# A change to a kernel

A Trainium2 kernel in Tile. Each change is traced through the code before it is run; then its result is given, and at the end why.

## The kernel

This version passes the check below. Parts that the changes do not touch are left out, as marked.

~~~python
from contextlib import ExitStack
import concourse.bass as bass
import concourse.tile as tile
from concourse import bass_utils, mybir
from concourse.masks import make_identity
from concourse._compat import with_exitstack
F32 = mybir.dt.float32
I32 = mybir.dt.int32
F32R = mybir.dt.float32r
BF = mybir.dt.bfloat16
AF = mybir.ActivationFunctionType
ALU = mybir.AluOpType
AX = mybir.AxisListType
PSUM = bass.MemoryType.PSUM
DRAM = bass.MemoryType.DRAM
NEG = -1.0e30
EPS = 1.0e-5
PT0, PT1, PT2 = (3, 3, 2)
TB, TF, TV = (-3.3, (1.02, 1.4, 2.1), 0.84)
TO = (2.3, 1.75)
TA = (-8.0, -7.4, -7.0, -6.6, -6.0, -5.8, -5.4)
TX, TG, TS = (-12.0, -6.0, (-4.5, -3.3))
TD = (6.6, 7.7, 7.9, 8.5, 9.5, 9.9, 10.3, 11.1)
TDM = (6.6, 7.7, 7.9, 8.5, 10.3, 10.7, 11.1, 12.0)
TDL = (5.2, 6.3, 6.4, 6.9, 7.7, 8.1, 8.5, 9.0)
LP, LV = (0.019, 1.192)
LQ = (0.0, 0.01, 0.02, 1.6)
LN = (0.563, 0.62, 1.3, 1.62, 2.62)
LE = tuple(-0.4 + 0.1 * i for i in range(8))
LC = (-0.58, -0.5, -0.57, -0.48, 0.05, 0.45, 1.3, 1.31, 1.75, 1.76)
LW = (2.53, 2.54, 2.55, 2.56)
T0, T1 = (0.0, -1.0)
LP0, LP1 = (-3.063, 0.706)
MT = (-3.0, -1.044, -0.081, 0.079, 0.264, 0.82, 0.69, 1.583, 0.71, 0.968, 1.97, 2.863)
EARLY, LS = 14, (0.3, 0.9, 2.0)
MTL = (-8.0, -6.5)
UA, UC, UM = (8.3, 8.033, 6.3)
GA, GM, GL = (0.037, 2.139, 0.75)
FB = (2, 2, 2, 2, 3, 6, 5, 4)
BK = (3, 2, 2)
EC = (0, 0, 0, 0, 0, 0, 0, 0, 0, 0, 0, 0, 0)
class Plan:
    def __init__(self):
        self.steps = []
    def due(self, t, steps, dt=0.0):
        for i, f in enumerate(steps):
            self.steps.append((t + i * dt, len(self.steps), f))
    def run(self):
        for _, _, f in sorted(self.steps, key=lambda x: x[:2]):
            f()
def lazy(make, n):
    made = []
    def step(i):
        def f():
            if not made:
                made.append(make())
                assert len(made[0]) == n
            made[0][i]()
        return f
    return [step(i) for i in range(n)]
@with_exitstack
def kernel_body(
    ctx: ExitStack,
    tc: tile.TileContext,
    x: bass.AP,
    w_dkv: bass.AP,
    w_uk: bass.AP,
    w_uv: bass.AP,
    w_uq: bass.AP,
    w_o: bass.AP,
    wqkv: bass.AP,
    q_scale: bass.AP,
    k_scale: bass.AP,
    wo: bass.AP,
    ln_g: bass.AP,
    ln_b: bass.AP,
    w1: bass.AP,
    b1: bass.AP,
    w2: bass.AP,
    b2: bass.AP,
    c: bass.AP,
    wmod: bass.AP,
    rope: bass.AP,
    out: bass.AP,
):
    nc = tc.nc
    B, T, D = x.shape
    assert T == 512 and D == 128
    DEPTH = wqkv.shape[0]
    NL = w_dkv.shape[1]
    NH, HD = 16, 8
    LH, LD = 8, 64
    INNER = LH * LD
    HID = w2.shape[1]
    NB = T // 128
    ASC = 1.0 / (HD ** 0.5)
    QKS = 8.0
    const = ctx.enter_context(tc.tile_pool(name="const", bufs=1))
    dram = ctx.enter_context(tc.tile_pool(name="dram", bufs=1, space=DRAM))
    psum = ctx.enter_context(tc.tile_pool(name="ps", bufs=1, space=PSUM))
    pair_stack = ctx.enter_context(ExitStack())
    pairs = pair_stack.enter_context(tc.tile_pool(name="pw", bufs=1, space=PSUM))
    later = {}
    turn = {}
    pending = {}
    def bank(tag, bufs):
        where = psum if tag == "m" else later["ps"]
        return where.tile([128, 512], F32, tag=tag, bufs=bufs, name=f"ps_{tag}")
    def two_banks():
        return pairs.tile([128, 2, 512], F32, tag="w", bufs=3, name="ps_w")
    def third(tag):
        i = turn[tag] = (turn.get(tag, -1) + 1) % 3
        if i == 2:
            return bank("x", 1)
        if tag == "e":
            for f in list(pending.values()):
                f()
            return later["e"][:, i, :]
        return bank(tag, BK[2])
    def copy(i, dst, src):
        (nc.scalar.copy, nc.vector.tensor_copy, nc.gpsimd.tensor_copy)[EC[i]](dst, src)
    def ps_s():
        return bank("s", BK[0])
    EXP_SET = "natural_log_exp_and_others"
    table = {"exp": None, "gelu": None}
    def act(kind, *a, **k):
        other = table["gelu" if kind == "exp" else "exp"]
        if kind == "exp" and table["set"] != "exp":
            pre = nc.scalar.preload_act_table_set(EXP_SET)
            if other is not None:
                after(pre, other)
            table["pre"] = pre
        table["set"] = kind
        ins = nc.scalar.activation(*a, **k)
        if kind == "exp":
            after(ins, table["pre"])
        elif other is not None:
            after(ins, other)
        table[kind] = ins
        return ins
    def after(ins, first):
        tc.add_manual_dep(
            ins.ins,
            first.ins.name,
            mybir.DependencyInfo(mybir.DependencyClass.NoSync, mybir.DependencyReason.DATA),
            reason="table set",
        )
    table["set"] = None
    strict = {"on": False}
    def matmul(*a, **k):
        ins = nc.tensor.matmul(*a, **k)
        return tc.keep_in_program_order(ins) if strict["on"] else ins
    def transpose(*a):
        ins = nc.tensor.transpose(*a)
        return tc.keep_in_program_order(ins) if strict["on"] else ins
    def in_order(f):
        def g():
            strict["on"] = True
            f()
            strict["on"] = False
        return g
    def rsqrt_steps(pool, v, shape, tag, eng, bufs=2):
        y = pool.tile(shape, F32, tag=tag + "y", bufs=bufs, name=tag + "y")
        t = pool.tile(shape, F32, tag=tag + "t", bufs=2, name=tag + "t")
        def s0():
            act("exp", t, v, AF.Ln)
            act("exp", y, t, AF.Exp, scale=-0.5)
        def s1():
            eng.tensor_tensor(t, y, y, ALU.mult)
        def s2():
            eng.scalar_tensor_tensor(t, t, -0.5, v, ALU.mult, ALU.mult)
        def s3():
            eng.scalar_tensor_tensor(y, t, 1.5, y, ALU.add, ALU.mult)
        def s2p():
            eng.tensor_tensor(t, t, v, ALU.mult)
            eng.tensor_scalar(t, t, -0.5, 1.5, ALU.mult, ALU.add)
        def s3p():
            eng.tensor_tensor(y, y, t, ALU.mult)
        return y, [s0, s1] + ([s2p, s3p] if eng is nc.gpsimd else [s2, s3])
    ident = const.tile([128, 128], F32, name="ident")
    make_identity(nc, ident)
    identb = const.tile([128, 128], BF, name="identb")
    nc.vector.tensor_copy(identb, ident)
    idm = const.tile([128, 2, 128], BF, name="idm")
    maskd = const.tile([128, 2, 128], BF, name="maskd")
    nc.gpsimd.memset(idm, 0.0)
    nc.gpsimd.memset(maskd, 0.0)
    for half in range(2):
        for a in range(2):
            v = idm[64 * half : 64 * half + 64, a, :]
            nc.gpsimd.affine_select(
                v, v, pattern=[[-1, 128]], compare_op=ALU.not_equal, fill=1.0, base=64 * a, channel_multiplier=1
            )
            v = maskd[64 * half : 64 * half + 64, a, :]
            nc.gpsimd.affine_select(
                v, v, pattern=[[-1, 128]], compare_op=ALU.is_ge, fill=NEG, base=64 * a, channel_multiplier=1
            )
    masks = []
    for first in (False, True):
        m = const.tile([128, 128], BF, name=f"maskl{int(first)}")
        nc.gpsimd.memset(m, 0.0)
        for half in range(2):
            mh = m[64 * half : 64 * half + 64]
            nc.gpsimd.affine_select(
                mh, mh, pattern=[[1, 128]], compare_op=ALU.is_ge, fill=-NEG, base=0, channel_multiplier=-1
            )
            nc.gpsimd.affine_select(
                mh, mh, pattern=[[-1, 128]], compare_op=ALU.is_ge, fill=-NEG, base=64, channel_multiplier=1
            )
        if first:
            nc.gpsimd.memset(m[0:64, 0:64], -NEG)
        masks.append(m)
    ones = const.tile([128, 128], F32, name="ones")
    nc.gpsimd.memset(ones, 1.0 / D)
    ys = const.tile([128, B, T + 1], F32, name="ys")
    nc.vector.memset(ys[64:128, :, 0:1], 0.0)
    mod = const.tile([128, 5, B], F32, name="mod")
    x1d = dram.tile([B * NB, 128, D], F32, name="x1d")
    wts = ctx.enter_context(tc.tile_pool(name="wts", bufs=1))
    weights = [{} for _ in range(DEPTH)]
    def load(other=False, **k):
        if other:
            return nc.scalar.dma_start(**k)
        return tc.keep_in_program_order(nc.sync.dma_start(**k))
    def split(src, shape, name):
        hi = wts.tile(shape, F32R, tag=name + "h", name=name + "h")
        lo = wts.tile(shape, F32R, tag=name + "l", name=name + "l")
        tc.keep_in_program_order(nc.scalar.copy(hi, src))
        tc.keep_in_program_order(nc.gpsimd.tensor_tensor(lo, src, hi.bitcast(F32), ALU.subtract))
        return hi, lo
    def stage(shape):
        t = wts.tile([128, 3 * INNER], F32, tag="stage", name="stage")
        n = 1
        for k in shape[1:]:
            n *= k
        v = t[:, :n]
        return v if len(shape) == 2 else v.rearrange("p (a b) -> p a b", a=shape[1])
    def weights_attn(l):
        W = weights[l]
        st_ = {}
        def f1():
            st_["t"] = stage([128, 3 * INNER])
            load(out=st_["t"], in_=wqkv[l])
        def g1():
            W["qkv"] = split(st_["t"], [128, 3 * INNER], "wq")
        def f2():
            st_["t"] = stage([128, 4, D])
            load(out=st_["t"], in_=wo[l].rearrange("(c p) d -> p c d", p=128))
        def g2():
            W["o"] = split(st_["t"], [128, 4, D], "wo")
        def f3():
            qk = st_["qk"] = wts.tile([128, 2, LD], F32, tag="qks", name="qks")
            load(out=qk[:, 0, :], in_=q_scale[l].unsqueeze(0).to_broadcast([128, LD]))
            load(out=qk[:, 1, :], in_=k_scale[l].unsqueeze(0).to_broadcast([128, LD]))
            rp = st_["t"] = stage([128, NB, 4 * LD]).rearrange("p n (j d) -> p n j d", j=4)
            load(out=rp, in_=rope.rearrange("n p j d -> p n j d"))
        def g3():
            k_ = st_["qk"][:, 1, :]
            tc.keep_in_program_order(nc.gpsimd.tensor_scalar(k_, k_, -QKS, None, ALU.mult))
            tab = W["tab"] = wts.tile([128, NB, 4, LD], F32, tag="tab", name="tab")
            for j in range(4):
                tc.keep_in_program_order(
                    nc.gpsimd.tensor_tensor(
                        tab[:, :, j, :],
                        st_["t"][:, :, j, :],
                        st_["qk"][:, j // 2, :].unsqueeze(1).to_broadcast([128, NB, LD]),
                        ALU.mult,
                    )
                )
        return [f1, g1, f2, g2, f3, g3]
    def weights_mlp(l):
        W = weights[l]
        st_ = {}
        def f1():
            lg = wts.tile([128, 2], F32, tag="lg", name="lg")
            load(out=lg[:, 0:1], in_=ln_g[l].unsqueeze(1))
            load(out=lg[:, 1:2], in_=ln_b[l].unsqueeze(1))
            bb = W["b"] = wts.tile([128, 7], F32, tag="bb", name="bb")
# ... lines 279 to 305 left out
        def f2():
            t = stage([128, 3, D])
            nc.gpsimd.memset(t, 0.0)
            st_["2"] = t
            for i, (o, n) in enumerate(HC):
                load(out=t[:n, i, :], in_=w2[l, o : o + n, :])
        def g2():
            W["2"] = split(st_["2"], [128, 3, D], "w2")
        return [f1, g1, f2, g2]
    tl_stack, at_stack = ctx.enter_context(ExitStack()), ctx.enter_context(ExitStack())
    tl = tl_stack.enter_context(tc.tile_pool(name="tl", bufs=1))
    at = at_stack.enter_context(tc.tile_pool(name="at", bufs=1, side="right"))
    wqp = at.tile([128, D], F32, name="wqp")
    wkp = at.tile([128, D], F32, name="wkp")
    wvp = at.tile([128, D], F32, name="wvp")
    wo_a = tl.tile([128, D], F32, name="wo_a")
    gad = dram.tile([B, D], F32, name="gad")
    gates = {}
    def load_gates(i):
        t = gates[i] = tl.tile([128, 2 * D], F32, tag="gab", bufs=2, name="gab")
        load(out=t, in_=gad[2 * i : 2 * i + 2].rearrange("b d -> (b d)").unsqueeze(0).to_broadcast([128, 2 * D]))
    prep_stack = ExitStack()
    pp = prep_stack.enter_context(tc.tile_pool(name="prep", bufs=1))
    c_sb = pp.tile([B, D], F32, name="c_sb")
    wm = stage([128, 6 * D])
    wd = pp.tile([128, NL], F32, name="wd")
    wuk = pp.tile([NL, D], F32, name="wuk")
    wuv = pp.tile([NL, D], F32, name="wuv")
    wuq = pp.tile([128, D], F32, name="wuq")
    def prep_loads():
        nc.scalar.dma_start(out=wm, in_=wmod)
        nc.scalar.dma_start(out=wuq, in_=w_uq)
        nc.sync.dma_start(out=wd, in_=w_dkv)
        nc.scalar.dma_start(out=wuk, in_=w_uk)
        nc.sync.dma_start(out=wuv, in_=w_uv)
        nc.scalar.dma_start(out=wo_a, in_=w_o)
    scT = pp.tile([128, B], F32, name="scT")
    def prep_silu():
        e = pp.tile([B, D], F32, name="e")
        act("exp", e, c_sb, AF.Exp, scale=-1.0)
        nc.vector.tensor_scalar(e, e, 1.0, None, ALU.add)
        nc.vector.reciprocal(e, e)
        nc.vector.tensor_tensor(e, e, c_sb, ALU.mult)
        p = bank("m", BK[2])
        nc.tensor.transpose(p[:, :B], e, ident[:B, :B])
        nc.vector.tensor_copy(scT, p[:, :B])
# ... lines 352 to 364 left out
    def prep_q():
        nc.vector.tensor_copy(
            wqp.rearrange("p (d h) -> p d h", h=NH), wuq.rearrange("p (h d) -> p d h", h=NH)
        )
    def prep_k():
        p = bank("m", BK[2])
        nc.tensor.transpose(p[:NL, :128], wd, ident)
        wdT = pp.tile([NL, 128], F32, name="wdT")
        nc.vector.tensor_copy(wdT, p[:NL, :128])
        p = bank("m", BK[2])
        nc.tensor.matmul(p[:, 0:128], lhsT=wdT, rhs=wuk, start=True, stop=True)
        nc.tensor.matmul(p[:, 128:256], lhsT=wdT, rhs=wuv, start=True, stop=True)
        nc.vector.tensor_copy(
            wkp.rearrange("p (d h) -> p d h", h=NH), p[:, 0:128].rearrange("p (h d) -> p d h", h=NH)
        )
        nc.scalar.copy(wvp, p[:, 128:256])
    def clamp(dst, src, tmp):
        nc.vector.tensor_scalar(tmp, src, 0.0, 2.0, ALU.is_ge, ALU.mult)
        nc.vector.scalar_tensor_tensor(dst, src, -1.0, src, ALU.mult, ALU.max)
        nc.vector.tensor_scalar(dst, dst, 0.25, None, ALU.max)
        nc.vector.scalar_tensor_tensor(dst, tmp, -1.0, dst, ALU.add, ALU.mult)
    def prep_gates():
        gt = pp.tile([128, B], F32, name="gt")
        gs = pp.tile([128, B], F32, name="gs")
# ... lines 389 to 392 left out
        ga = pp.tile([B, D], F32, name="ga")
        g0 = pp.tile([B, D], F32, name="g0")
        g1 = pp.tile([B, D], F32, name="g1")
# ... lines 396 to 398 left out
    NS = 4
# ... lines 400 to 402 left out
    def new_stack(i):
        q_ = at.tile([128, NH // 4, T], BF, name=f"qst{i}")
        k_ = at.tile([128, NH // 4, T], BF, name=f"kst{i}")
        for par in range(2):
            nc.sync.dma_start(
                out=k_[64 * par + R0 : 64 * par + R1], in_=minus.unsqueeze(1).to_broadcast([2, NH // 4, T])
            )
        qst.append(q_)
        kst.append(k_)
    def new_vau(i):
        v_ = at.tile([128, NB, NH * 9 + 24], F32, name=f"vau{i}")
        nc.gpsimd.memset(v_, 1.0)
        vau.append(v_)
    st = {}
    def load_x(b):
        t = tl.tile([128, NB, D], F32, tag="xt", bufs=6, name="xt")
        load(out=t, in_=x[b].rearrange("(n p) d -> p n d", p=128))
        st[b] = {"x": t}
    def lnorm(src, dst, pool=False):
        s6 = tl.tile([128, NB, 6], F32, tag="s6", bufs=2, name="s6")
        mv = tl.tile([128, NB, 2], F32, tag="mv", bufs=2, name="mv")
        ve = tl.tile([128, NB], F32, tag="ve", bufs=2, name="ve")
# ... lines 425 to 442 left out
    def stage_a(b):
        s = st[b]
        def a1():
            s["xn"] = tl.tile([128, NB, D], F32, tag="xn", bufs=2, name="xn")
            lnorm(s["x"], s["xn"], False)
        def a2():
            p = bank("m", BK[2])
            for n in range(NB):
                nc.tensor.transpose(p[:, n * 128 : (n + 1) * 128], s["xn"][:, n, :], ident)
            h = at.tile([128, T], F32, tag="hT", bufs=2, name="hT")
            nc.scalar.activation(h, p, AF.Identity, scale=mod[:, 0, b : b + 1], bias=mod[:, 1, b : b + 1])
            s["h"] = h
        def proj(w, key):
            def f():
                p = bank("m", BK[2])
                nc.tensor.matmul(p, lhsT=w, rhs=s["h"], start=True, stop=True)
                sp = at.tile([128, 3, T], BF, tag=key, bufs=2, name=key)
                rest = nc.vector if b == 0 else nc.gpsimd
                r = at.tile([128, T], F32, tag="spl", bufs=2, name="spl")
                copy(0, sp[:, 0, :], p)
                nc.vector.tensor_tensor(r, p, sp[:, 0, :], ALU.subtract)
                copy(1, sp[:, 1, :], r)
                rest.tensor_tensor(sp[:, 2, :], r, sp[:, 1, :], ALU.subtract)
                s[key] = sp
            return f
        def put(key):
            def f():
                sp = s[key]
                d = dram.tile([6, HD, NH, T], BF, tag=key + "d", bufs=3, name=key + "d")
                for o, n, part in ((0, 3, 0), (3, 2, 1), (5, 1, 2)):
                    src = sp[:, 0:n] if key == "kd" else sp[:, part : part + 1].to_broadcast([128, n, T])
                    load(b == 0 and key == "kd", out=d[o : o + n].rearrange("s d h t -> (d h) s t"), in_=src)
                s[key] = d
            return f
# ... lines 477 to 492 left out
    def load_stack(i):
        b, half = divmod(i, 2)
        for par in range(2):
            rows = slice(64 * par, 64 * par + R0)
            hs = slice(8 * par + 4 * half, 8 * par + 4 * half + 4)
            for st_, key in ((qst, "qd"), (kst, "kd")):
                load(b == 0 and key == "kd", out=st_[i % NS][rows], in_=st[b][key][:, :, hs, :].rearrange("s d h t -> (s d) h t"))
    def stacks(u):
        j = 2 * (u % 2)
        return (t[u // 2 % NS][:, j : j + 2] for t in (qst, kst))
    def stage_b(u):
# ... lines 504 to 527 left out
        def mmax(dst, src):
            nc.vector.tensor_reduce(dst, src, AX.X, ALU.max)
        def b3(hp):
            def f():
                if hp == 0:
                    s["mx", g] = at.tile([128, NB, 4], F32, tag="mx", bufs=2, name="mx")
                p = two_banks()
                for par in range(2):
                    mm(p, 0, hp, par, 3)
                mmax(s["mx", g][:, 3, hp::2], p)
            return f
        def b20(hp):
            def f():
                p = two_banks()
                for par in range(2):
                    mm(p, 0, hp, par, 2)
                for par in range(2):
                    mm(p, 384, hp, par, 0)
                mx = s["mx", g]
                mmax(mx[:, 2, hp::2], p[:, :, 0:384])
                mmax(mx[:, 0, hp::2], p[:, :, 384:512])
            return f
        def b1():
            p = two_banks()
            for hp in range(2):
                for par in range(2):
                    mm(p, 256 * hp, hp, par, 1)
            mmax(
                s["mx", g][:, 1, :].rearrange("p (r h) -> p r h", r=2),
                p.rearrange("p r (h k) -> p r h k", h=2),
            )
        def fin():
            mx = s["mx", g]
            nm = at.tile([128, NB, 4, 2], BF, tag="nm", bufs=2, name="nm")
            nc.gpsimd.tensor_copy(nm[:, :, :, 0], mx)
            nc.gpsimd.tensor_tensor(nm[:, :, :, 1], mx, nm[:, :, :, 0], ALU.subtract)
            s["nm", g] = nm
        def fin2():
            nm = s.pop(("nm", g))
            p = bank("m", BK[2])
            for n in range(NB):
                nc.tensor.matmul(
                    p[:8, n * 128 : (n + 1) * 128],
                    lhsT=nm[:, n].rearrange("p h s -> p (h s)"),
                    rhs=identb,
                    start=True,
                    stop=True,
                )
            nt = at.tile([8, T], BF, tag="nt", bufs=2, name="nt")
            copy(2, nt, p[:8, :])
            s["nt", g] = nt
        def fin3():
            nt = s.pop(("nt", g))
            for h in range(4):
                r0 = 64 * (h // 2) + R0
                load(out=qs[r0 : r0 + 2, h % 2, :], in_=nt[2 * h : 2 * h + 2, :])
        return [b3(0), b20(0), b1, b3(1), b20(1), fin, fin2, fin3]
    SEG = {0: (0, 0, 512), 1: (1, 0, 384), 3: (1, 384, 128), 2: (2, 0, 256)}
    def stage_c(u):
        b, g = divmod(u, 4)
        s = st[b]
        qs, ks = stacks(u)
        va = vau[b % 3]
        pts = {}
        def mm(p, off, kb, hp, par):
            r0 = 64 * par
            nc.tensor.matmul(
                p[:, par, off : off + T - 128 * kb],
                lhsT=ks[r0 : r0 + R1, hp, kb * 128 : (kb + 1) * 128],
                rhs=qs[r0 : r0 + R1, hp, kb * 128 : T],
                start=True,
                stop=True,
                skip_group_check=True,
            )
        def zero(v, n):
            nc.gpsimd.affine_select(
                v, v, pattern=[[0, n], [1, 128]], compare_op=ALU.is_ge, fill=0.0, base=0, channel_multiplier=-1
            )
        def c0(hp):
            def f():
                pt = at.tile([128, 2, 512], F32, tag="pt0", bufs=PT0, name="pt0")
                p = two_banks()
                for par in range(2):
                    mm(p, 0, 0, hp, par)
                    pts[2 * par + hp, 0] = pt[:, par, :]
                act("exp", pt, p, AF.Exp, scale=ASC)
                zero(pt[:, :, 0:128], 2)
            return f
        def c1(hp):
            def f():
                pt = at.tile([128, 2, 512], F32, tag="pt1", bufs=PT1, name="pt1")
                p = two_banks()
                for kb, off in ((1, 0), (3, 384)):
                    for par in range(2):
                        mm(p, off, kb, hp, par)
                for par in range(2):
                    pts[2 * par + hp, 1] = pt[:, par, :]
                act("exp", pt, p, AF.Exp, scale=ASC)
                for off in (0, 384):
                    zero(pt[:, :, off : off + 128], 2)
            return f
        def c2():
            pt = at.tile([128, 2, 2, 256], F32, tag="pt2", bufs=PT2, name="pt2")
            p = two_banks()
            for hp in range(2):
                for par in range(2):
                    mm(p, 256 * hp, 2, hp, par)
                    pts[2 * par + hp, 2] = pt[:, par, hp, :]
            act("exp", pt.rearrange("p r h k -> p r (h k)"), p, AF.Exp, scale=ASC)
            zero(pt.rearrange("p r h k -> p (r h) k")[:, :, 0:128], 4)
        def avk(kb):
            def f():
                if kb == 0:
                    pts["p"] = bank("m", BK[2])
                p = pts["p"]
                seg, off, n = SEG[kb]
                for hl in range(4):
                    h = 8 * (hl // 2) + 2 * g + hl % 2
                    mm_ = nc.tensor.matmul(
                        p[32 * hl : 32 * hl + 32, kb * 128 : T],
                        lhsT=va[:, kb, h * 9 : h * 9 + 32],
                        rhs=pts[hl, seg][:, off : off + n],
                        start=(kb == 0),
                        stop=(kb == 2),
                        skip_group_check=True,
                    )
                    if hl == 0:
                        tc.keep_in_program_order(mm_)
                if kb == 2:
                    if g % 2 == 0:
                        s["o"] = tl.tile([128, 2, T], F32, tag="o", bufs=2, name="o")
                    copy(3, s["o"][:, g % 2, :], p)
            return f
        def put():
            if g == 0:
                s["od"] = dram.tile([NH, HD + 1, T], F32, tag="od", bufs=2, name="od")
            if g % 2 == 0:
                return
            od = s["od"].rearrange("(r k j h) e t -> r k h e j t", r=2, k=2, j=2)
            for hl in range(4):
                load(out=od[hl // 2, g // 2, hl % 2], in_=s["o"][32 * hl : 32 * hl + HD + 1])
        return [c0(0), c0(1), c1(0), c1(1), c2] + [avk(kb) for kb in (0, 1, 3, 2)] + [put]
    def stage_d(b):
        s = st[b]
        def d1():
            s["ctx"] = tl.tile([128, T], F32, tag="ctx", bufs=2, name="ctx")
            s["rd"] = tl.tile([128, NH * T // 128], F32, tag="rd", bufs=2, name="rd")
            load(out=s["rd"], in_=s["od"][:, HD, :].rearrange("h (c t) -> h c t", c=8))
            load(out=s["ctx"], in_=s["od"][:, 0:HD, :])
        def d1r():
            tc.keep_in_program_order(nc.vector.reciprocal(s["rd"], s["rd"]))
            wog = s["wog"] = tl.tile([128, D], F32, tag="wog", bufs=2, name="wog")
            j = b % 2
            nc.gpsimd.tensor_tensor(wog, gates[b // 2][:, j * D : (j + 1) * D], wo_a, ALU.mult)
        def d1w():
            s["rdd"] = dram.tile([NH, T], F32, tag="rdd", bufs=2, name="rdd")
            load(out=s["rdd"].rearrange("h (c t) -> (h c) t", c=8), in_=s["rd"])
        def d1b():
            s["rb"] = tl.tile([128, T], F32, tag="rb", bufs=1, name="rb")
            load(out=s["rb"], in_=s["rdd"].unsqueeze(1).to_broadcast([NH, HD, T]))
        def d2():
            tc.keep_in_program_order(nc.gpsimd.tensor_tensor(s["ctx"], s["ctx"], s["rb"], ALU.mult))
            s["cT"] = s["ctx"]
        def d3():
            p = bank("m", BK[2])
            for n in range(NB):
                i_ = nc.tensor.matmul(
                    p[:, n * 128 : (n + 1) * 128],
                    lhsT=s["cT"][:, n * 128 : (n + 1) * 128],
                    rhs=s["wog"],
                    start=True,
                    stop=True,
                )
                if n == 0:
                    tc.keep_in_program_order(i_)
            xf = s["x"].rearrange("p n d -> p (n d)")
            nc.vector.tensor_tensor(xf, p, xf, ALU.add)
            s["xn2"] = tl.tile([128, NB, D], F32, tag="xn", bufs=2, name="xn2")
            lnorm(s["x"], s["xn2"], True)
        def d3w():
            load(out=x1d[b * NB : (b + 1) * NB].rearrange("n p d -> p n d"), in_=s["x"])
        def d4():
            p = bank("m", BK[2])
            for n in range(NB):
                nc.tensor.transpose(p[:, n * 128 : (n + 1) * 128], s["xn2"][:, n, :], ident)
            nc.scalar.activation(
                ys[0:64, b, 0:T], p[0:64], AF.Identity, scale=mod[0:64, 2, b : b + 1], bias=mod[0:64, 3, b : b + 1]
            )
            nc.scalar.activation(
                ys[64:128, b, 1 : T + 1],
                p[64:128],
                AF.Identity,
                scale=mod[64:128, 2, b : b + 1],
                bias=mod[64:128, 3, b : b + 1],
            )
            del st[b]
        return [d1, d1r, d1w, d1b, d2, d3, d3w, d4]
    HC = [(o, min(128, HID - o)) for o in range(0, HID, 128)]
    def mm3(p, wh, wl, mh, ml, start, stop):
        matmul(p, lhsT=wh, rhs=mh, start=start, stop=False)
        matmul(p, lhsT=wh, rhs=ml, start=False, stop=False)
        matmul(p, lhsT=wl, rhs=mh, start=False, stop=stop)
    pool = {}
    sl = {}
    FLAT = dict(zip(("hh", "hl", "sq", "t1", "t2", "r", "pr", "pT"), FB))
    FOUR = {"qT": ("wk", 2), "kT": ("wk", 2), "v1": ("wk", 2), "oh": ("wo", 1), "ol": ("wo", 1)}
    def flat(tag):
        return pool["wk"].tile([128, T], F32, tag=tag, bufs=FLAT[tag], name=tag)
    def four(tag):
        where, bufs = FOUR[tag]
        return pool[where].tile([128, 4, T], F32, tag=tag, bufs=bufs, name=tag)
    def small(tag, shape, bufs):
        return pool["wk"].tile(shape, F32, tag=tag, bufs=bufs, name=tag)
    def open_wk():
        at_stack.close()
        pair_stack.close()
        later["ps"] = ctx.enter_context(tc.tile_pool(name="pl", bufs=1, space=PSUM))
        later["e"] = later["ps"].tile([128, 2, 512], F32, name="ps_e")
        pool["wk"] = ctx.enter_context(tc.tile_pool(name="wk", bufs=1, side="right"))
    def open_wo():
        tl_stack.close()
        pool["wo"] = ctx.enter_context(tc.tile_pool(name="wo", bufs=1))
        pool["v2"] = []
        for i in range(2):
            v_ = pool["wo"].tile([128, NB, INNER], F32, name=f"v2_{i}")
            nc.gpsimd.memset(v_[0:64, 0, :], 0.0)
            pool["v2"].append(v_)
    def proj_steps(l, b):
        W = weights[l]
        s = sl[l, b] = {}
        y = ys[:, b, 0:T]
        def p0():
            hh = flat("hh").bitcast(F32R)
            hl = flat("hl").bitcast(F32R)
            copy(4, hh, y)
            nc.gpsimd.tensor_tensor(hl, y, hh.bitcast(F32), ALU.subtract)
            s["h"] = hh, hl
            s["q"] = four("qT")
            s["k"] = four("kT")
            s["v1"] = four("v1")
        def pair(n0):
            loc = {}
            def mm(n, j):
                cols = slice(n * 128, (n + 1) * 128)
                def f():
                    hh, hl = s["h"]
                    wqh, wql = W["qkv"]
                    p = ps_s()
                    wc = slice(j * INNER, (j + 1) * INNER)
                    matmul(p, lhsT=hh[:, cols], rhs=wqh[:, wc], start=True, stop=False)
                    matmul(p, lhsT=hh[:, cols], rhs=wql[:, wc], start=False, stop=False)
                    matmul(p, lhsT=hl[:, cols], rhs=wqh[:, wc], start=False, stop=True)
                    if j == 2:
                        copy(5, s["v1"][:, n, :], p)
                        return
                    if "ss" not in loc:
                        loc["ss"] = small("ss", [128, 2, 2, LH], 2)
                    pv = p.rearrange("p (h d) -> p h d", d=LD)
                    sq = flat("sq").rearrange("p (h d) -> p h d", d=LD)
                    nc.scalar.activation(sq, pv, AF.Square)
                    t1 = flat("t1").rearrange("p (h d) -> p h d", d=LD)
                    t2 = flat("t2").rearrange("p (h d) -> p h d", d=LD)
                    for k, t in enumerate((t1, t2)):
                        nc.vector.tensor_tensor(
                            t,
                            pv,
                            W["tab"][:, n, 2 * j + k, :].unsqueeze(1).to_broadcast([128, LH, LD]),
                            ALU.mult,
                        )
                    nc.vector.tensor_reduce(loc["ss"][:, n - n0, j, :], sq, AX.X, ALU.add)
                    r = flat("r").rearrange("p (h d) -> p h d", d=LD)
                    nc.gpsimd.tensor_tensor(
                        r.rearrange("p h (x d) -> p h x d", x=2),
                        t1.rearrange("p h (x d) -> p h x d", x=2),
                        t2.rearrange("p h (x d) -> p h x d", x=2)[:, :, ::-1, :],
                        ALU.add,
                    )
                    loc["r", n, j] = r
                return f
            def norm():
                ss = loc["ss"]
                nc.gpsimd.tensor_scalar(ss, ss, 1.0e-24, None, ALU.max)
                rk, nwt = rsqrt_steps(pool["wk"], ss, [128, 2, 2, LH], "rk", nc.gpsimd, 5)
                for f in nwt:
                    f()
                for n in (n0, n0 + 1):
                    s["rq", n] = rk[:, n - n0, 0, :]
                loc["rk"] = rk
            def kn(n):
                def f():
                    r = loc["r", n, 1]
                    nc.gpsimd.tensor_tensor(
                        r, r, loc["rk"][:, n - n0, 1, :].unsqueeze(2).to_broadcast([128, LH, LD]), ALU.mult
                    )
                return f
            def tr(n, j):
                def f():
                    p = third("m")
                    r = loc.pop(("r", n, j)).rearrange("p h d -> p (h d)")
                    for hp in range(4):
                        transpose(
                            p[:, hp * 128 : (hp + 1) * 128], r[:, hp * 128 : (hp + 1) * 128], ident
                        )
                    copy(
                        6 + j,
                        s["qk"[j]][:, :, n * 128 : (n + 1) * 128],
                        p.rearrange("p (c t) -> p c t", c=4),
                    )
                return f
            steps = []
            for n in (n0, n0 + 1):
                steps += [mm(n, 0), mm(n, 1), mm(n, 2), tr(n, 0)]
            return steps + [norm, kn(n0), kn(n0 + 1), tr(n0, 1), tr(n0 + 1, 1)]
        def shift_v():
            nc.sync.dma_start(out=pool["v2"][b % 2][64:128], in_=s["v1"][0:64])
            nc.sync.dma_start(out=pool["v2"][b % 2][0:64, 1:NB], in_=s["v1"][64:128, 0 : NB - 1])
        steps = [p0]
        for n in range(0, NB, 2):
            steps += pair(n)
        return steps + [shift_v]
    def chunk_steps(l, b, cc):
        s = sl[l, b]
        loc = {}
        q0 = 128 * cc
        mk = masks[int(cc == 0)]
        def s0(half):
            def f():
                pending[l, b, cc, half] = s1(half)
                for hp in (2 * half + 1, 2 * half):
                    for w in range(2):
                        k0 = q0 + 64 * w - 64
                        parts = [(0, k0, 128)] if k0 >= 0 else [(0, 0, 64), (64, 0, 64)]
                        for par in range(2):
                            r0 = 64 * par
                            for o, kk, n in parts:
                                matmul(
                                    later["e"][64 * w : 64 * w + 64, par, hp * 128 + o : hp * 128 + o + n],
                                    lhsT=s["q"][r0 : r0 + 64, hp, q0 + 64 * w : q0 + 64 * w + 64],
                                    rhs=s["k"][r0 : r0 + 64, hp, kk : kk + n],
                                    start=True,
                                    stop=True,
                                    skip_group_check=True,
                                )
            return f
        def s1(half):
            def f():
                if pending.pop((l, b, cc, half), None) is None:
                    return
                m = small("m", [128, 4], 6)
                den = small("den", [128, 4], 6)
                pr = flat("pr").rearrange("p (h k) -> p h k", h=4)
                for i in range(4):
                    hp, par = 2 * half + i // 2, i % 2
                    nc.vector.tensor_tensor_reduce(
                        pr[:, i, :],
                        later["e"][:, par, hp * 128 : (hp + 1) * 128],
                        mk,
                        s["rq", cc][:, 2 * hp + par : 2 * hp + par + 1],
                        3.0e38,
                        ALU.add,
                        ALU.min,
                        m[:, i : i + 1],
                    )
                loc[half] = pr, den, m
            return f
        def ex(half, i):
            def f():
                pr, den, m = loc[half]
                act(
                    "exp",
                    pr[:, i, :],
                    pr[:, i, :],
                    AF.Exp,
                    scale=-1.0,
                    bias=m[:, i : i + 1],
                    accum_out=den[:, i : i + 1],
                )
            return f
        def nrm(half):
            def f():
                pr, den, _ = loc[half]
                nc.vector.reciprocal(den, den)
                nc.gpsimd.tensor_tensor(pr, pr, den.unsqueeze(2).to_broadcast([128, 4, 128]), ALU.mult)
            return f
        def s2(half):
            def f():
                p = third("m")
                for i in range(4):
                    transpose(p[:, i * 128 : (i + 1) * 128], loc[half][0][:, i, :], ident)
                pT = flat("pT").rearrange("p (h q) -> p h q", h=4)
                copy(8 + half, pT.rearrange("p h q -> p (h q)"), p)
                loc["pT", half] = pT
            return f
        def s3(half):
            def f():
                if half == 0:
                    if cc == 0:
                        s["oh"] = four("oh").bitcast(F32R)
                        s["ol"] = four("ol").bitcast(F32R)
                    loc["p"] = third("m")
                p = loc["p"]
                for i in range(2):
                    hp = 2 * half + i
                    for w in range(2):
                        v = pool["v2"][b % 2] if w == 0 else s["v1"]
                        for par in range(2):
                            h = 2 * hp + par
                            matmul(
                                p[64 * par : 64 * par + 64, hp * 128 + 64 * w : hp * 128 + 64 * w + 64],
                                lhsT=v[:, cc, h * LD : (h + 1) * LD],
                                rhs=loc["pT", half][:, 2 * i + par, 64 * w : 64 * w + 64],
                                start=True,
                                stop=True,
                                skip_group_check=True,
                            )
                if half == 1:
                    pv = p.rearrange("p (c t) -> p c t", c=4)
                    oh = s["oh"][:, :, q0 : q0 + 128]
                    copy(10, oh, pv)
                    nc.vector.tensor_tensor(s["ol"][:, :, q0 : q0 + 128], pv, oh.bitcast(F32), ALU.subtract)
            return f
        exps = [ex(half, i) for half in range(2) for i in range(4)]
        return exps + [s0(0), s1(0), s0(1), s1(1), nrm(0), nrm(1), s2(0), s2(1), s3(0), s3(1)]
    def out_steps(l, b):
        s = sl[l, b]
        loc = {}
        def f(hp):
            def g():
                if hp == 0:
                    loc["p"] = third("m")
                p = loc["p"]
                woh, wol = weights[l]["o"]
                mm3(p, woh[:, hp, :], wol[:, hp, :], s["oh"][:, hp, :], s["ol"][:, hp, :], hp == 0, hp == 3)
                if hp == 3:
                    for r0, o in ((0, 0), (64, 1)):
                        v = ys[r0 : r0 + 64, b, o : o + T]
                        nc.vector.tensor_tensor(v, p[r0 : r0 + 64], v, ALU.add)
                    del sl[l, b]
            return g
        return [f(hp) for hp in range(4)]
    z_ = {}
    rsd = [dram.tile([B, T], F32, name=f"rsd{l}") for l in range(DEPTH)]
    mvs = {}
    roots = {}
    def put_roots(l, b, p):
        rs = roots.pop((l, b))
        transpose(p[: 2 * NB, 0:128], rs.rearrange("p i n -> p (i n)"), ident)
        t = small("rst", [2 * NB, 128], 1)
        nc.vector.tensor_copy(t, p[: 2 * NB, 0:128])
        nc.sync.dma_start(out=rsd[l][b : b + 2].rearrange("b (n t) -> (b n) t", n=NB), in_=t)
    def variance(l, b, p):
        if b % 2 == 0:
            mvs[l, b] = small("lmv", [128, 2, NB, 2], 2)
        mv = mvs[l, b - b % 2][:, b % 2]
        for n in range(NB):
            transpose(p[:, n * 128 : (n + 1) * 128], ys[:, b, n * 128 : (n + 1) * 128], ident)
        s6 = small("ms6", [128, NB, 6], 2)
        for n in range(NB):
            nc.vector.bn_stats(s6[:, n, :], p[:, n * 128 : (n + 1) * 128])
        for n in range(NB):
            nc.vector.bn_aggr(mv[:, n, :], s6[:, n, :])
    def stat_steps(l, b):
        def f1():
            variance(l, b, third("m"))
        def f2():
            if b % 2 == 0:
                return
            ve = small("lve", [128, 2, NB], 2)
            nc.gpsimd.tensor_scalar(ve, mvs.pop((l, b - 1))[:, :, :, 1], EPS, None, ALU.add)
            rs, nwt = rsqrt_steps(pool["wk"], ve, [128, 2, NB], "ls", nc.gpsimd, 2)
            for f in nwt:
                f()
            roots[l, b - 1] = rs
        def f3():
            if b % 2 == 1:
                put_roots(l, b - 1, third("m"))
        return [f1, f2, f3]
    def mlp_steps(l, b):
        last = l == DEPTH - 1
        W = weights[l]
# ... lines 1008 to 1027 left out
        def f0p():
            if b >= EARLY and b % 2 == 0:
                put_roots(l, b, third("e"))
        def f1():
            s["rs"] = flat("hh")
            nc.sync.dma_start(out=s["rs"], in_=rsd[l][b].unsqueeze(0).to_broadcast([128, T]))
        def f2():
            z = flat("r")
            nc.vector.tensor_tensor(z, ys[:, b, 0:T], s["rs"], ALU.mult)
            zh = flat("t1").bitcast(F32R)
            zl = flat("t2").bitcast(F32R)
            copy(11, zh, z)
            nc.vector.tensor_tensor(zl, z, zh.bitcast(F32), ALU.subtract)
            s["zT"] = zh, zl
        def gate(i):
            def f():
                zh, zl = s["zT"]
                p = ps_s()
                mm3(p, W["1"][0][:, 3 + i, :], W["1"][1][:, 3 + i, :], zh, zl, True, True)
                g = flat("pT")
                act("gelu", g, p, AF.Gelu, bias=W["b"][:, 3 + i : 4 + i])
                s["g", i] = g
            return f
        def up(i):
            def f():
                zh, zl = s["zT"]
                p = ps_s() if b < 2 else third("e")
                mm3(p, W["1"][0][:, i, :], W["1"][1][:, i, :], zh, zl, True, True)
                u = flat("pr")
                nc.vector.scalar_tensor_tensor(u, p, W["b"][:, i : i + 1], s["g", i], ALU.add, ALU.mult)
                if i == 0:
                    s["u"] = four("qT").bitcast(F32R), four("kT").bitcast(F32R)
                uh, ul = (t[:, i, :] for t in s["u"])
                copy(12, uh, u)
                nc.gpsimd.tensor_tensor(ul, u, uh.bitcast(F32), ALU.subtract)
# ... lines 1063 to 1084 left out
        def f5():
            gy = flat("hl")
            for r0, o in ((0, 0), (64, 1)):
                nc.scalar.activation(
# ... lines 1089 to 1094 left out
            for n in range(NB):
                transpose(p[:, n * 128 : (n + 1) * 128], gy[:, n * 128 : (n + 1) * 128], ident)
            ot = flat("sq")
            nc.vector.tensor_tensor(ot, p, s["x1"], ALU.add)
            nc.sync.dma_start(
# ... lines 1100 to 1109 left out
    minus = pp.tile([2, T], BF, name="minus")
# ... lines 1111 to 1115 left out
    NU = 4 * B
# ... lines 1117 to 1136 left out
    for u in range(NU):
        bs = lazy(lambda u=u: stage_b(u), 8)
        due(UA * (u + TB), bs[:5], 0.2 * UA)
        for t, f in zip(TF, bs[5:]):
            due(UA * (u + TB + t), [f])
        cs = lazy(lambda u=u: stage_c(u), 10)
# ... lines 1143 to 1145 left out
    for b in range(B):
        if b >= 1:
            for t, f in zip(TA, lazy(lambda b=b: stage_a(b), 7)):
                due(UA * (4 * b + t), [f])
            for i, t in enumerate(TS):
# ... lines 1151 to 1153 left out
        if b >= 2:
            due(UA * (4 * b + TX), [lambda b=b: load_x(b)])
        for t, f in zip({B - 2: TDM, B - 1: TDL}.get(b, TD), lazy(lambda b=b: stage_d(b), 8)):
            due(UA * (4 * b + t), [f])
    due(UA * min(12, NU), weights_attn(0), 1.5 * UA)
# ... lines 1159 to 1162 left out
    for l in range(DEPTH):
        last = l == DEPTH - 1
        t0 = start - LP0 * UC
        def put(t, f):
            due(t0 + UC * t, [in_order(f) if T0 <= t < 4 * B + T1 else f])
        for b in range(B):
            steps = lazy(lambda l=l, b=b: proj_steps(l, b), 2 + 13 * (NB // 2))
            first, step = (LP0, LP1) if b == 0 else (4 * (b - 1) + LP, 1.0)
            put(first - (0.0 if b == 0 else 0.5), steps[0])
            for j in range(NB // 2):
                ps = steps[1 + 13 * j : 14 + 13 * j]
                for i in range(2):
                    for t, f in zip(LQ, ps[4 * i : 4 * i + 4]):
                        put(first + step * (2 * j + i) + t, f)
                for t, f in zip(LN, ps[8:]):
                    put(first + step * (2 * j + 1) + t, f)
            put(first + step * 3 + LV, steps[-1])
            for cc in range(NB):
                for t, f in zip(LE + LC, lazy(lambda l=l, b=b, cc=cc: chunk_steps(l, b, cc), 18)):
                    put(4 * b + cc + t, f)
            for t, f in zip(LW, lazy(lambda l=l, b=b: out_steps(l, b), 4)):
                put(4 * b + 3 + t, f)
            if b < EARLY:
                for t, f in zip(LS, lazy(lambda l=l, b=b: stat_steps(l, b), 3)):
                    put(4 * b + 3 + LW[-1] + t, f)
        due(t0 + 8 * UC, weights_mlp(l), 2 * UC)
        freed = t0 + UC * (4 * (B - 1) + 3 + LW[-1] + 0.17)
        t1 = max(t0 + 4 * B * UC + GM, freed - UM * (B - 2 + MTL[0]) + 0.1)
        for b in range(B):
            for t, f in zip(MTL + MT, lazy(lambda l=l, b=b: mlp_steps(l, b), 13 + int(last))):
                due(t1 + UM * (b + t), [f])
        if not last:
            due(freed, weights_attn(l + 1), UM)
        start = max(t1 + UM * B + GL, freed + 0.1)
    plan.run()
_INS = [
# ... lines 1199 to 1219 left out
def kernel(**inputs):
# ... lines 1221 to 1228 left out
    for name, a in feed:
        a = _np.ascontiguousarray(a)
        arrays[f"in_{name}_dram"] = a
        args.append(nc.dram_tensor(f"in_{name}_dram", a.shape, _mybir.dt.from_np(a.dtype), kind="ExternalInput").ap())
    shape = inputs["L0_attn_x"].shape
    args.append(nc.dram_tensor("out_0_dram", tuple(shape), _mybir.dt.float32, kind="ExternalOutput").ap())
# ... lines 1235 to 1239 left out
~~~

## The check

Each version is built for the chip and then run in the instruction-level simulator with its race detector on. The run must end, and the outputs must be finite and agree with the reference within bounds. A version can fail by a data race, a semaphore race, a deadlock, NaN or inf, wrong values, a read of memory that it has not written, or a refusal by the build. The simulator fills memory that was never written with NaN and refuses most reads of bytes that still belong to an earlier tile. Tile gives a tile its slot at its first write; tiles of one tag take their slots in the order in which the code first writes them, while other ready work may be reordered; a deadlock over slots is found when the kernel is built. The race detector takes semaphore waits and drains, with what follows from them, as order. Queue order serves between TensorE's matmuls and transposes, except in the row-tile case below; on another engine it does not order a compute instruction's write after an earlier compute instruction's read, whatever the distance. It also counts as data races, when nothing orders them, two engines on one PSUM bank and 32-partition quadrant, reads included; two matmuls from different row tiles of one tiling mode into one bank and quadrant; and two Pool instructions in which different Q7 cores both read or both write the same 16 partitions, the cores being counted from each operand's start partition. A wait on an engine's compute instruction covers its earlier compute instructions. Most reads of SBUF or PSUM bytes last written under another tensor's name are refused, padding included.

## Change 1, to the kernel above

~~~diff
--- before.py
+++ after.py
@@ -24,19 +24,19 @@
 TDM = (6.6, 7.7, 7.9, 8.5, 10.3, 10.7, 11.1, 12.0)
 TDL = (5.2, 6.3, 6.4, 6.9, 7.7, 8.1, 8.5, 9.0)
 LP, LV = (0.019, 1.192)
-LQ = (0.0, 0.01, 0.02, 1.6)
-LN = (0.563, 0.62, 1.3, 1.62, 2.62)
-LE = tuple(-0.4 + 0.1 * i for i in range(8))
-LC = (-0.58, -0.5, -0.57, -0.48, 0.05, 0.45, 1.3, 1.31, 1.75, 1.76)
+LQ = (0.0, 0.01, 0.02, 1.4)
+LN = (0.563, 0.62, 1.3, 2.29, 3.29)
+LE = tuple(-0.3 + 0.1 * i for i in range(8))
+LC = (-0.40, -0.35, -0.39, -0.33, 0.15, 0.55, 1.3, 1.31, 1.75, 1.76)
 LW = (2.53, 2.54, 2.55, 2.56)
 T0, T1 = (0.0, -1.0)
-LP0, LP1 = (-3.063, 0.706)
+LP0, LP1 = (-3.5, 0.706)
 MT = (-3.0, -1.044, -0.081, 0.079, 0.264, 0.82, 0.69, 1.583, 0.71, 0.968, 1.97, 2.863)
 EARLY, LS = 14, (0.3, 0.9, 2.0)
 MTL = (-8.0, -6.5)
 UA, UC, UM = (8.3, 8.033, 6.3)
 GA, GM, GL = (0.037, 2.139, 0.75)
-FB = (2, 2, 2, 2, 3, 6, 5, 4)
+FB = (2, 2, 2, 2, 3, 2, 4, 5, 4)
 BK = (3, 2, 2)
 EC = (0, 0, 0, 0, 0, 0, 0, 0, 0, 0, 0, 0, 0)
 class Plan:
@@ -729,7 +729,7 @@
         matmul(p, lhsT=wl, rhs=mh, start=False, stop=stop)
     pool = {}
     sl = {}
-    FLAT = dict(zip(("hh", "hl", "sq", "t1", "t2", "r", "pr", "pT"), FB))
+    FLAT = dict(zip(("hh", "hl", "sq", "t1", "t2", "rq", "r", "pr", "pT"), FB))
     FOUR = {"qT": ("wk", 2), "kT": ("wk", 2), "v1": ("wk", 2), "oh": ("wo", 1), "ol": ("wo", 1)}
     def flat(tag):
         return pool["wk"].tile([128, T], F32, tag=tag, bufs=FLAT[tag], name=tag)
@@ -795,7 +795,7 @@
                             ALU.mult,
                         )
                     nc.vector.tensor_reduce(loc["ss"][:, n - n0, j, :], sq, AX.X, ALU.add)
-                    r = flat("r").rearrange("p (h d) -> p h d", d=LD)
+                    r = flat(("rq", "r")[j]).rearrange("p (h d) -> p h d", d=LD)
                     nc.gpsimd.tensor_tensor(
                         r.rearrange("p h (x d) -> p h x d", x=2),
                         t1.rearrange("p h (x d) -> p h x d", x=2),
~~~

### Trace

1. The diff, hunk by hunk.
- `LQ`: `tr(n, 0)` moves from 1.6 to 1.4.
- `LN`: `tr(n0, 1)` and `tr(n0+1, 1)` move from 1.62 and 2.62 to 2.29 and 3.29.
- `LE`, `LC`: the exponentials start at -0.3, and `s0`, `s1`, `nrm` move later.
- `LP0`: -3.063 becomes -3.5, so `t0 = start - LP0 * UC` moves.
- `FB`, `FLAT`: a new tag "rq" with 2 slots; "r" falls from 6 to 4.
- `mm`: `flat(("rq", "r")[j])` puts q in "rq" and k in "r".

2. Space and name pairing. `FB` held 2+2+2+2+3+6+5+4 = 26 tiles of [128, 512] F32. It now holds 2+2+2+2+3+2+4+5+4 = 26. Nine names pair with nine numbers: t2 3, rq 2, r 4, pr 5, pT 4. The pool does not grow. The tag "rq" meets no other printed `pool["wk"]` tag; `s["rq", n]` is only a dict key for a slice of `rk`. Index j is 0 or 1 at that line, because `if j == 2:` returns earlier, so the tuple index holds.

3. New operand "rq". It is SBUF, F32, and the Pool add writes all 512 columns before `tr(n, 0)` reads them through `loc.pop(("r", n, j))`. Shape and dtype equal those of the old tile. No unwritten byte is read.

4. Can two "rq" slots stall? A tile is written at `first + step*n` and last read at +1.4. For b ≥ 1 with step 1.0, n=0 is written at 0.0 and freed at 1.4, and n=2 is written at 2.0.
For b = 0, step is 0.706: n=0 is written at -3.5 and its read is at -2.1; n=2 is written at -3.5 + 1.412 = -2.088. The free is emitted 0.012 units earlier, about 0.1 after multiplication by `UC`, with no tie. n=1 is read at -1.394 and n=3 is written at -1.382. n=2 is read at -0.688, and b=1 first writes at 0.019. With the old 1.6 this would have crossed; with 1.4 each reader is emitted before the slot's next writer.

5. Can four "r" slots stall? If a Pool add waited for a later transpose, "t1" and "t2" would stay held, then the "s" banks, then strict PE order: a cycle. For b ≥ 1 the k tile n is written at `first + n + 0.01`. Even n = 2j is read at 2j + 1 + 2.29 = n + 3.29; odd n = 2j+1 is read at 2j + 1 + 3.29 = n + 3.29. Tile n+4 is written at n + 4.01, so at most four live.
For b = 0 the writes are -3.49, -2.784, -2.078, -1.372 and the last reads -0.504, 0.496, 0.908, 1.908. The tiles of b=1 want those slots at 0.029, 1.029, 2.029 and 3.029. All four reads come earlier. The sequence repeats for a middle batch and ends without a successor in the last.

6. Does k arrive before `s0` reads it? Chunk cc reads key columns up to block cc. For b ≥ 1, relative to 4b, `first` is -3.981, so `tr(n, 1)` falls at -0.691, 0.309, 1.309, 2.309; `s0` falls at -0.40, 0.60, 1.60, 2.60. For b = 0 the transposes fall at -0.504, 0.496, 0.908, 1.908 against the same `s0` times. The tightest gap is 0.104 units, in emission order, and the tracked write-then-read dependency carries it on. The q transposes of b=0 fall at -2.1, -1.394, -0.688 and 0.018, well before use.

7. Normalisation order. `norm` at 0.563 after the odd tile follows both `ss` writes. `kn` at 0.62 and 1.3 precedes transposes at 2.29 and 3.29. The rows of `rk` live from `norm` to `s1(1)` of the odd chunk: for j=0, from -2.418 to 0.67 relative to 4b. One comes every two units, so two overlap; `rky` has 5 slots.

8. Chunk order. Within a chunk: `s0(0)` -0.40, `s0(1)` -0.39, `s1(0)` -0.35, `s1(1)` -0.33, exps -0.3 to 0.4, `nrm(0)` 0.15, `nrm(1)` 0.55, `s2` 1.3. `ex(0, 3)` is at 0.0, before `nrm(0)`; `ex(1, 3)` is at 0.4, before `nrm(1)`. `loc[half]` exists before any `ex`. "pr" lives from -0.35 to 1.31; the next chunks open at 0.65 and 1.65, so four live of 5. "m" and "den" need two each of 6.

9. PSUM. `later["e"]` is rewritten at cc + 0.60, after `s1` at cc - 0.33, and any `third("e")` in between flushes `pending` first. Row halves `par` write separate banks `later["e"][..., par, ...]`, so the different-row-tile hazard that the Trainium skill's PSUM page describes does not arise between them. Do the moved `third("m")` calls break into a held bank? In fraction-of-unit terms they fall at 0.309 and 0.419. The held spans are `s3` 0.75–0.76 and `out_steps` 0.53–0.56; none of the steady-state calls falls inside.
For b = 0, 0.496, 0.908 and 1.908 also miss the spans, since chunk 0 holds from 1.75 to 1.76.

10. "v1" is written for b+2 at 4b + 4.039 while `s3(1)` of b reads until 4b + 4.76. Is that a cycle? The blocked item is the ACT copy, holding one "s" bank. The next `ps_s` is at 4b + 5.019, and the PE work up to 4.76 needs banks "m" and "x" only, so `s3` is reached and the slot frees. The moved `tr(1, 1)` at 4b + 4.309 and `tr(3, 0)` at 4b + 4.419 copy into "kT" and "qT" of b+1, whose slots are already held. It closes.

11. Move of `t0`. The first projection sits at `t0 + LP0*UC = start`, unchanged; `shift_v` of b=0 stays at start + 3.31 UC, and chunks move later. `freed`, `t1` and `weights_mlp` follow `t0`. At a layer change, next-layer `tr(0, 0)` lands at start + 1.4 UC, at least 18.3 after b=15's MLP origin, or 2.90 UM; the 13 steps of a non-last MLP end at 1.97. The "qT" tiles of `up` are then released. Lines 1159-1162, which set the first `start`, are left out.

12. The MLP's "r": printed `f2` takes one tile per batch and its readers are in the same step, so four suffice. Lines 1008-1027 and 1063-1084 are left out, and further "r" users there cannot be excluded.

13. Weighing: no printed line gives a cycle, an unordered access or a changed value. The riskiest new access is the Pool write of "rq" for b=0, n=2, closed by -2.1 against -2.088; next is "r" at exactly four live tiles, closed by n + 3.29 against n + 4.01. The remaining doubt is a slot deadlock in unseen MLP lines. The forecast is a pass.

Verdict before the run: it passes the check (chance of passing: 88 in 100).

### Result

The version passed the check.

## Why change 1 passed

A near version read memory that it had not written, or went out of bounds:

~~~text
RuntimeError: Attempt to read data for sbuf tensor kT_10726 (id: 947) accessed memory that's potentially conflicting with
  - qst2_183 (line 404, id: 33)
~~~

From that version to this one:

~~~diff
--- before.py
+++ after.py
@@ -31,5 +31,5 @@
 LW = (2.53, 2.54, 2.55, 2.56)
 T0, T1 = (0.0, -1.0)
-LP0, LP1 = (-3.063, 0.706)
+LP0, LP1 = (-3.5, 0.706)
 MT = (-3.0, -1.044, -0.081, 0.079, 0.264, 0.82, 0.69, 1.583, 0.71, 0.968, 1.97, 2.863)
 EARLY, LS = 14, (0.3, 0.9, 2.0)
~~~

The tight place is the first batch's "kT". `s0` of chunk `cc` reads key columns up to block `cc`, and the plan sorts steps by time. Tile orders a read only behind writes that the code emitted before it.

With `LP0, LP1 = (-3.5, 0.706)` and the later `LN`, `tr(0, 1)` comes at -3.5 + 0.706 + 2.29 = -0.504, and `s0(0)` of chunk 0 at -0.40. For chunk 1 the times are 0.496 and 0.60. Both gaps are 0.104. Chunks 2 and 3 have 0.908 against 1.60 and 1.908 against 2.60. Later batches start from `LP`, not `LP0`; their first key transpose is at -0.691 relative to 4b.

The near version kept -3.063. The four transposes then fall at -0.067, 0.933, 1.345 and 2.345. The first two come after their `s0` at -0.40 and 0.60, so `rhs=s["k"]...` is emitted before the copy that fills it. The bytes still belong to qst2, a tile of the pool that `at_stack.close()` ended, and the message names kT against qst2. The reading step is likely `s0` of batch 0, chunk 0, since the message names no instruction. The rule, that most reads of bytes still an earlier tile's are refused, comes from the check and the message.

On a chip. No chip run of this version is shown, and a pass in the simulator leaves that open.

The trace in hindsight. The forecast was right. Step 6 decided it, with the right transposes, reads and 0.104 gap.

Step 10 is false in "needs banks "m" and "x" only": before 4b + 4.76, `s0` of the next batch's chunk 1, at 4b + 4.60 and 4.61, also writes `later["e"]`. The step's conclusion survives the run.

Step 9's "any `third("e")` in between flushes `pending` first" is too wide: when `i == 2`, `third` returns bank "x" before the flush. That call does not touch `later["e"]`, so the step's conclusion stands.

Step 13 ranked the "rq" write first; the near run broke at the kT read of step 6.

Step 11's "b=15" assumes a batch count that is not printed, and its release of the "qT" tiles rests on left-out lines. Step 12's doubt about further "r" users was also left open. The pass settles both doubts for the build and simulator.

To carry over. When the constants that place a pipeline's transposes move later, recompute the first batch by its own start and step: each write of a key block must be emitted before the first chunk that reads it.
